# A change to a kernel

A Trainium2 kernel in Tile. Each change is traced through the code before it is run; then its result is given, and at the end why.

## The inputs

The reference program's inputs, by name, type and shape:

~~~text
x: float32 [8, 512, 256]
ctx_1024: float32 [8, 64, 256]
mask_BxSxS2_ik1: int32 [8, 512, 64]
L0_attn_W_q: float32 [256, 256]
L0_attn_W_k: float32 [256, 256]
L0_attn_W_v: float32 [256, 256]
L0_attn_W_o: float32 [256, 256]
L0_attn_W_down_kv: float32 [256, 64]
L0_attn_W_up_k: float32 [64, 256]
L0_attn_W_up_v: float32 [64, 256]
L0_ffn_W_exp: float32 [256, 1024]
L0_ffn_b_exp: float32 [1024]
L0_ffn_up_weights: float32 [10, 512, 2, 2]
L0_ffn_up_bias: float32 [1024]
L0_ffn_down_weights: float32 [10, 512, 2, 2]
L0_ffn_W_con: float32 [1024, 256]
L0_ffn_b_con: float32 [256]
L0_ffn_down_bias: float32 [256]
L1_attn_wq: float32 [1024, 256]
L1_attn_w_kv_down: float32 [128, 256]
L1_attn_w_k_up: float32 [1024, 128]
L1_attn_w_v_up: float32 [1024, 128]
L1_attn_wo: float32 [256, 1024]
L1_xattn_Wq1: float32 [256, 512]
L1_xattn_Wk1: float32 [256, 512]
L1_xattn_Wv1: float32 [256, 512]
L1_xattn_Wk2: float32 [256, 512]
L1_xattn_Wv2: float32 [256, 512]
L1_xattn_Wo: float32 [512, 256]
L1_xattn_bo: float32 [256]
L1_ffn_gamma: float32 [256]
L1_ffn_beta: float32 [256]
L1_ffn_router_w: float32 [8, 256]
L1_ffn_W1: float32 [8, 256, 1024]
L1_ffn_W2: float32 [8, 1024, 256]
~~~

## The kernel

This version passes the check below. Parts that the changes do not touch are left out, as marked.

~~~python
from contextlib import ExitStack, contextmanager
from functools import partial
import numpy as np
import concourse.bass as bass
import concourse.tile as tile
from concourse import mybir
from concourse._compat import with_exitstack
from concourse.masks import make_identity
F32 = mybir.dt.float32
I32 = mybir.dt.int32
AF = mybir.ActivationFunctionType
ALU = mybir.AluOpType
AX = mybir.AxisListType
PSUM = bass.MemoryType.PSUM
P = 128
S = 512
D = 256
S2 = 64
NT = S // P
KC = D // P
NEG = -1.0e30
LN_EPS = 1e-5
PE = mybir.EngineType.PE
ALL = {PE, mybir.EngineType.Activation, mybir.EngineType.DVE, mybir.EngineType.Pool}
SLOT = 2048
TILES = 2
def _pipeline(units, stages, later=None, pieces=1):
    units = list(units)
# ... lines 29 to 33 left out
        for _ in range(pieces):
# ... lines 35 to 39 left out
def decoder_kernel(ctx: ExitStack, tc: tile.TileContext, a: dict, out: bass.AP):
    nc = tc.nc
    NB = a["x"].shape[0]
    NE = a["mo_w1"].shape[0]
    REGION = NB * S
    ETILES = REGION // P
# ... lines 46 to 49 left out
    const = ctx.enter_context(tc.tile_pool(name="const", bufs=1))
    ring = ctx.enter_context(tc.tile_pool(name="ring", bufs=8))
    work = ctx.enter_context(tc.tile_pool(name="work", bufs=2))
    pp = {}
    @contextmanager
    def psum(name, s, t, o):
        pool_of = partial(tc.tile_pool, space=PSUM, reuse_waits="tile")
# ... lines 57 to 63 left out
    def phase(name):
        return tc.tile_pool(name=name, bufs=2, side="right", reuse_waits="tile")
    def slot(name):
        return ring.tile([P, SLOT], F32, tag="slot", name=name)
    def s_tile(name):
        return pp["s"].tile([P, 2, 512], F32, tag="s", name=name)
    def t_tile(name):
        return pp["t"].tile([P, 4, P], F32, tag="t", name=name)
    def o_tile(name):
        return pp["o"].tile([P, 512], F32, tag="o", name=name)
    def u_tile(name):
        return t_tile(name).rearrange("p i n -> p (i n)") if pp["one"] else o_tile(name)
    n_evac = [0]
    def evac(dst, src):
        n_evac[0] += 1
        if n_evac[0] % 2:
            dve.tensor_copy(dst, src)
        else:
            act.copy(dst, src)
    ident = const.tile([P, P], F32, name="ident")
    make_identity(nc, ident)
    mhalf = const.tile([P, NT], F32, name="mhalf")
# ... lines 86 to 97 left out
    xs = [const.tile([P, NT, D], F32, name=f"x{b}") for b in range(NB)]
# ... lines 99 to 147 left out
    def transposed(dst, src, width=D):
        for c in range(width // P):
            t = t_tile("tT")
# ... lines 151 to 153 left out
    def x_transposed(b):
        xT = work.tile([P, KC, S], F32, tag="xT", name="xT")
        transposed(xT, xs[b])
        return xT
    def norm_tiles():
        return [work.tile([P, NT, n], F32, tag=tag, name=tag) for tag, n in (("st", 6), ("mv", 2))]
    def statistics(norm, r, tiles):
        st, mv = norm
        for i in tiles:
            dve.bn_stats(st[:, i, :], r[:, i, :])
            dve.bn_aggr(mv[:, i, :], st[:, i, :])
# ... lines 165 to 169 left out
        ve = work.tile([P, NT], F32, tag="ve", name="ve")
        rs = work.tile([P, NT], F32, tag="rs", name="rs")
        dve.tensor_scalar(ve, mv[:, :, 1], LN_EPS, None, ALU.add)
        pool.tensor_tensor(rs, ve, mhalf, ALU.pow)
        def scaling(held=lambda instruction: instruction):
# ... lines 175 to 189 left out
    def r_tile():
        return work.tile([P, NT, D], F32, tag="r", name="r", bufs=1)
    def project_and_norm(b, lhs, w, n, plus, later=None):
        r = r_tile()
        def piece(i2):
            o = u_tile("o_out").rearrange("p (i n) -> p i n", i=2)
            for j in range(2):
                i = 2 * i2 + j
                for c in range(n):
                    pe.matmul(
                        o[:, j, :],
                        lhsT=lhs[:, c, i * P : (i + 1) * P],
                        rhs=w[:, c, :],
                        start=(c == 0),
                        stop=(c == n - 1),
                    )
            dve.tensor_tensor(r[:, 2 * i2 : 2 * i2 + 2, :], o, plus[:, 2 * i2 : 2 * i2 + 2, :], ALU.add)
            if i2 == NT // 2 - 1:
                normed(xs[b], r)
        for i2 in range(NT // 2):
            if later is None:
                piece(i2)
            else:
                later.append(partial(piece, i2))
    def p_tile(n=S, bufs=3):
        return ph.tile([P, 2, n], F32, tag="p", name="p", bufs=bufs)
    def pt_tile(bufs=2):
        return ph.tile([P, 2, NT, P], F32, tag="pt", name="pt", bufs=bufs)
    def col(name, n):
        return work.tile([P, n], F32, tag=name, name=name, bufs=4)
    def masked_softmax(s, p, m, n, scale, sums, at):
        nm = col("nm", 2)
        for j in range(2):
            dve.tensor_tensor_reduce(
                out=p[:, j, 0:n],
                in0=s[:, j, 0:n],
                in1=m,
                scale=-scale,
                scalar=3.0e38,
                op0=ALU.add,
                op1=ALU.min,
                accum_out=nm[:, j : j + 1],
            )
        for j in range(2):
            act.activation(
                p[:, j, 0:n], p[:, j, 0:n], AF.Exp,
                bias=nm[:, j : j + 1], scale=-1.0, accum_out=sums[:, at + j : at + j + 1],
            )
    def probs_transposed(p, pt, n):
        for j in range(2):
            t = t_tile("tP")
# ... lines 241 to 243 left out
    def butterfly_ops(bfly, bias_row, ahead=4):
# ... lines 245 to 275 left out
        waiting, coefs, last = [], 0, None
        for fetch, run, mult in stages():
            waiting.append((fetch and fetch(), run, mult))
            coefs += fetch is not None
            while coefs == ahead:
                w, run, mult = waiting.pop(0)
# ... lines 282 to 285 left out
        for w, run, mult in waiting:
# ... lines 287 to 289 left out
    live = {}
    def nothing(*_):
        pass
    def l0_prepare(b):
        def turn(c):
            if c == 0:
                live["xT", b] = work.tile([P, KC, S], F32, tag="xT", name="xT")
            t = t_tile("tT")
            for i in range(NT):
                pe.transpose(t[:, i, :], xs[b][:, i, c * P : (c + 1) * P], ident)
            act.copy(live["xT", b][:, c, :], t.rearrange("p i n -> p (i n)"))
        def latent():
            xT = live["xT", b]
            latT = work.tile([P, S], F32, tag="lat", name="lat")
            o = t_tile("o_lat").rearrange("p i n -> p (i n)")
            for k in range(KC):
                pe.matmul(o, lhsT=wlat[:, k, :], rhs=xT[:, k, :], start=(k == 0), stop=(k == KC - 1))
            act.copy(latT, o)
            live["lat", b] = latT
        def values(half):
            latT = live["lat", b]
# ... lines 311 to 327 left out
        act.activation(k, s, AF.Identity, bias=aug)
# ... lines 329 to 344 left out
    def l0_maxima(b, g, i):
# ... lines 346 to 348 left out
        pairs = [s_tile("s_sc") for _ in range(2)]
# ... lines 350 to 352 left out
        def most(heads):
            for h in heads:
                dve.tensor_tensor_reduce(
# ... lines 356 to 358 left out
                    scale=1.0,
# ... lines 360 to 362 left out
                    accum_out=mx[:, i, h : h + 1],
                )
        def diagonals():
            for h in range(4):
                dve.tensor_scalar(
# ... lines 368 to 373 left out
                    accum_out=unread[:, h : h + 1],
# ... lines 375 to 395 left out
        live[name, b, g] = t
    def l0_probs(b, g, kt):
# ... lines 398 to 401 left out
        heads = [(s2[h // 2][:, h % 2, :], h, slice(32 * h, 32 * h + 32)) for h in range(4)]
# ... lines 403 to 411 left out
        for s in s2:
            pt = ph.tile([P, 2, S], F32, tag="pt", name="pt", bufs=2)
# ... lines 414 to 452 left out
    def l0_output(b):
        made = {}
        def turn(c):
            if c == 0:
                if b == NB - 1:
                    made["aT"] = work.tile([P, KC, S], F32, tag="xT", name="aT")
                else:
                    made["aT"] = ph.tile([P, KC, S], F32, tag="aT", name="aT", bufs=1)
            aT = made["aT"]
            t = t_tile("tT")
            for i in range(NT):
                pe.transpose(t[:, i, :], live["att", b][:, i, c * P : (c + 1) * P], ident)
            act.copy(aT[:, c, :], t.rearrange("p i n -> p (i n)"))
        def product(i2):
            if i2 == 0:
                made["r"], made["norm"] = r_tile(), norm_tiles()
            aT, r = made["aT"], made["r"]
            o = t_tile("o_out").rearrange("p (j i) n -> p j (i n)", j=2)
            for j in range(2):
                i = 2 * i2 + j
                for c in range(KC):
                    pe.matmul(
                        o[:, j, :], lhsT=aT[:, c, i * P : (i + 1) * P], rhs=wo0[:, c, :], start=(c == 0), stop=(c == KC - 1)
                    )
            dve.tensor_tensor(r[:, 2 * i2 : 2 * i2 + 2, :], o, xs[b][:, 2 * i2 : 2 * i2 + 2, :], ALU.add)
            if b == NB - 1:
                statistics(made["norm"], r, (2 * i2, 2 * i2 + 1))
                if i2 == 1:
                    normed(xs[b], r, on_act=True, then=ends, norm=made["norm"])
        def scaled_parts():
# ... lines 483 to 492 left out
            ve = work.tile([P, NT], F32, tag="ve", name="ve")
            rs = work.tile([P, NT], F32, tag="rs", name="rs")
# ... lines 495 to 503 left out
    with tc.tile_pool(name="bfly", bufs=1, side="right") as bfly, phase("l0_self") as ph, psum("a", 3, 1, 1):
# ... lines 505 to 514 left out
        units = [(b, g) for b in range(NB) for g in range(4)]
# ... lines 516 to 518 left out
        with tc.manual_schedule(engines=ALL):
            turn0, turn1, latent, values0, values1 = l0_prepare(0)
# ... lines 521 to 547 left out
            output, parts = None, iter(())
            for n, (b, g) in enumerate(units):
# ... lines 550 to 552 left out
                ahead = units[n + 3] if n + 3 < len(units) else None
                after = units[n + 1] if n + 1 < len(units) else None
                if g == 0:
                    before = l0_prepare(b + 1) if b + 1 < NB else [nothing] * 5
                turn0, turn1, latent, values0, values1 = before
                turned0, turned1, product0, product1, scaled_parts = output or [nothing] * 4 + [None]
# ... lines 559 to 586 left out
                for kt in range(NT):
                    rest = l0_maxima(*maxima.pop(0)) if maxima else [nothing, nothing]
# ... lines 589 to 613 left out
                    if kt == 2 and n and g == 0:
                        output = l0_output(b - 1)
# ... lines 616 to 633 left out
    wqT = slot("wqT").rearrange("p (c n) -> p c n", c=KC)
    kd_ku = slot("kd_ku")
    wkdT = kd_ku[:, 0:256].rearrange("p (c n) -> p c n", c=KC)
    wkuT = kd_ku[:, 256:1280]
    wvuT = slot("vu")[:, 0:1024]
    tabs = slot("tabs")
    cs = tabs[:, 0:1024].rearrange("p (t n) -> p t n", t=2)
    causal = tabs[:, 1024:1536]
    def weights_of_layer_1():
# ... lines 643 to 649 left out
        sp.dma_start(out=causal, in_=a["causal"])
    def turned_x(b, xT=None):
        if xT is None:
            xT = work.tile([P, KC, S], F32, tag="xT", name="xT")
        for c in range(KC):
            t = t_tile("tT")
            for i in range(NT):
                pe.transpose(t[:, i, :], xs[b][:, i, c * P : (c + 1) * P], ident)
            act.copy(xT[:, c, :], t.rearrange("p i n -> p (i n)"))
        return xT
    def l0x_keys(b):
        bd = ph.tile([P, KC, 8, S2], F32, tag="bd", name="bd")
        for c in range(KC):
            pool.tensor_tensor(
                bd[:, c],
                ctxT[:, c, b * S2 : (b + 1) * S2].unsqueeze(1).to_broadcast([P, 8, S2]),
                hmask.unsqueeze(2).to_broadcast([P, 8, S2]),
# ... lines 667 to 670 left out
        bias = ph.tile([P, NT, S2], F32, tag="bias", name="bias")
        dve.tensor_scalar(bias, mi, 1.0, 4.0e9, ALU.subtract, ALU.mult)
        live["bd", b], live["bias", b] = bd, bias
    def l0x_scores(b, i):
        xT, bd, bias = live["xT", b], live["bd", b], live["bias", b]
        if i == 0:
            live["sums", b] = ph.tile([P, NT, 16], F32, tag="sums", name="sums")
        ss = [s_tile("s_xs") for _ in range(2)]
        for c in range(KC):
            for r in range(4):
                quarter = slice(32 * r, 32 * r + 32)
                pe.matmul(
                    ss[r // 2][:, r % 2, c * P : (c + 1) * P],
                    lhsT=xT[quarter, c, i * P : (i + 1) * P],
# ... lines 685 to 689 left out
        mx = col("mx16", 16)
        for j, s in enumerate(ss):
            dve.tensor_tensor(
                p[:, 8 * j : 8 * j + 8].rearrange("p (r h) k -> p r h k", r=2),
                s[:, :, 0 : 2 * P].rearrange("p r (h k) -> p r h k", k=S2),
                bias[:, i, :].unsqueeze(1).unsqueeze(1).to_broadcast([P, 2, 4, S2]),
# ... lines 696 to 698 left out
        pool.tensor_tensor(p, p, mx.unsqueeze(2).to_broadcast([P, 16, S2]), ALU.subtract)
        live["p", b, i] = p
    def l0x_exps(b, i):
        act.activation(live["p", b, i], live["p", b, i], AF.Exp, scale=0.25)
    def l0x_sums(b, i):
        dve.tensor_reduce(live["sums", b][:, i, :], live["p", b, i], AX.X, ALU.add)
    def l0x_transposes(b, i):
        pf = live.pop(("p", b, i)).rearrange("p h k -> p (h k)")
        if i == 0:
            live["pt", b] = ph.tile([P, 8, S], F32, tag="pt", name="pt", bufs=1)
        pt = live["pt", b]
        for c in range(2):
            t = t_tile("tP")
            for h in range(4):
                pe.transpose(t[:, h, :], pf[:, (4 * c + h) * P : (4 * c + h + 1) * P], ident)
            act.copy(pt[:, 4 * c : 4 * c + 4, i * P : (i + 1) * P], t)
    def l0x_values(b):
        pt = live.pop(("pt", b))
        s = s_tile("s_xpv")
        for c in range(KC):
            for r in range(4):
                pe.matmul(
                    s[32 * r : 32 * r + 32, c, :],
                    lhsT=v2[b % 2][:, 4 * c + r, :],
                    rhs=pt[:, 2 * r + c, :],
# ... lines 724 to 727 left out
        for c in range(KC):
            act.copy(oT[:, c, :], s[:, c, :])
        live["oT", b] = oT
        if b + 2 < NB:
            l0x_context(b + 2)
    def l0x_context(b):
        for j in range(2):
            sp.dma_start(
                out=v2[b % 2][64 * j : 64 * (j + 1), :, 16 * j : 16 * (j + 1)],
                in_=a["ctx"][b * S2 : (b + 1) * S2, :].rearrange("k (h two n) -> k h two n", two=2, n=16)[:, :, j, :],
            )
    def l0x_back(b):
        oT, sums = live.pop(("oT", b)), live.pop(("sums", b))
        rsum = ph.tile([P, NT, 16], F32, tag="rsum16", name="rsum16")
        for i in range(NT):
            dve.reciprocal(
                rsum[:, i, :].rearrange("p (c r e) -> p c r e", c=KC, r=4),
                sums[:, i, :].rearrange("p (r c e) -> p c r e", c=KC, r=4),
            )
        rx = ph.tile([P, NT, D], F32, tag="rx", name="rx", bufs=1)
        for i2 in range(2):
            t = t_tile("tO")
            for j in range(2):
                i = 2 * i2 + j
                for c in range(KC):
                    pe.transpose(t[:, 2 * j + c, :], oT[:, c, i * P : (i + 1) * P], ident)
            two = slice(2 * i2, 2 * i2 + 2)
            dve.tensor_tensor(
                rx[:, two, :].rearrange("p i (h n) -> p (i h) n", n=16),
                t.rearrange("p i (h n) -> p (i h) n", n=16),
                rsum[:, two, :].rearrange("p i h -> p (i h)").unsqueeze(2).to_broadcast([P, 32, 16]),
                ALU.mult,
            )
            (pool if b else dve).tensor_tensor(rx[:, two, :], rx[:, two, :], xs[b][:, two, :], ALU.add)
        normed(xs[b], rx, on_act=True, then=backs)
    pieces, backs, ends, pluses = [], [], [], []
    def ffn(b):
        xT = turned_x(b, ph.tile([P, KC, S], F32, tag="xF", name="xF", bufs=1))
        made = {}
        def up(f):
            s = o_tile("s_h") if f % 2 else t_tile("s_h").rearrange("p i n -> p (i n)")
            for c in range(KC):
                pe.matmul(
                    s,
                    lhsT=wup[:, c, f * P : (f + 1) * P],
                    rhs=xT[:, c, :],
# ... lines 774 to 776 left out
            act.activation(gates[f], s, AF.Gelu, bias=upb[:, f : f + 1])
        def plus():
            made["xb"] = work.tile([P, NT, D], F32, tag="att", name="xb")
            pool.tensor_tensor(made["xb"], xs[b], dnb.unsqueeze(1).to_broadcast([P, NT, D]), ALU.add)
        def down(n):
            if n == 0:
                made["r"] = r_tile()
            xb, r = made["xb"], made["r"]
            i, half = n // 2, n % 2
            i2, j = i // 2, i % 2
            if j == 0 and half == 0:
                made["o"] = (t_tile("o_out").rearrange("p i n -> p (i n)") if i2 else o_tile("o_out")).rearrange(
                    "p (i n) -> p i n", i=2
                )
            for f in range(4 * half, 4 * half + 4):
                pe.matmul(
                    made["o"][:, j, :],
# ... lines 794 to 800 left out
            two = slice(2 * i2, 2 * i2 + 2)
            dve.tensor_tensor(r[:, two, :], made["o"], xb[:, two, :], ALU.add)
            if i2 == 1:
                normed(xs[b], r, on_act=True, then=ends)
        pluses.append(plus)
        pieces.extend(partial(up, f) for f in range(8))
        pieces.extend(partial(down, n) for n in range(2 * NT))
    with phase("l0_context_ffn") as ph, tc.manual_schedule(engines=ALL):
# ... lines 809 to 813 left out
        live["xT", 0] = turned_x(0)
# ... lines 815 to 818 left out
        def wdn_piece(f):
            t = t_tile("tW")
            for j in range(4):
                pe.transpose(t[:, j, :], wdnT[:, j % 2, (f + j // 2) * P : (f + j // 2 + 1) * P], ident)
            act.copy(wdn[:, f : f + 2, :].rearrange("p f n -> p (f n)"), t.rearrange("p j n -> p (j n)"))
        steps_ = [(b, i) for b in range(NB) for i in range(NT)]
        turn0, turn1, product0, product1, _ = unfinished
        def some(n):
            for _ in range(n):
                if pieces:
                    pieces.pop(0)()
        def run(queue):
            if queue:
                queue.pop(0)()
        for n, aside in enumerate((None, turn0, turn1, product0)):
# ... lines 834 to 837 left out
        for n in range(NT):
            l0x_sums(*steps_[n])
            l0x_transposes(*steps_[n])
        l0x_keys(1)
        live["xT", 1] = turned_x(1)
        l0x_values(0)
        for f in range(0, 8, 2):
            wdn_piece(f)
        l0x_scores(*steps_[NT])
        l0x_back(0)
        product1()
        l0x_exps(*steps_[NT])
        run(backs)
        ffn(0)
        run(pluses)
        for n in range(NT + 1, len(steps_) + 3):
            b, i = n // NT, n % NT
            early = b == 1 or n == 2 * NT
            if i == 2 and b > 1:
                run(backs)
            if n < len(steps_):
                l0x_scores(b, i)
            if n <= len(steps_):
                l0x_sums(*steps_[n - 1])
                l0x_transposes(*steps_[n - 1])
            if i == 1:
                run(ends)
            if i == 1 and b > 1:
                l0x_back(b - 1)
            some(2)
            if i == 0:
                l0x_values(b - 1)
            if n < len(steps_):
                l0x_exps(b, i)
            if i == 2 and b + 1 < NB:
                live["xT", b + 1] = turned_x(b + 1)
            some(1 if early else 2)
            if i == 0 and b + 1 < NB:
                l0x_keys(b + 1)
            elif i == 1 and b == 1:
                l0x_keys(b + 1)
            if i == 3:
                run(pluses)
            if i == 2 and b > 1:
                ffn(b - 1)
        run(pluses)
        run(ends)
        while pieces:
            run(pieces)
        run(ends)
    turned = slot("turned").rearrange("p (two j n) -> p two j n", two=2, j=2)
    woT1 = slot("woT1").rearrange("p (c n) -> p c n", c=8)
    sp.dma_start(out=woT1, in_=rows(a["at_woT"]))
    def big_tile(name, bufs=1):
        return ph.tile([P, 8, S], F32, tag="big", name=name, bufs=bufs)
    dram = ctx.enter_context(tc.tile_pool(name="dram", bufs=1, space=bass.MemoryType.DRAM))
    rows_in = dram.tile([NE * REGION, ROW], F32, name="rows_in")
    total = dram.tile([NB * S + P, D], F32, name="total")
    keep = ctx.enter_context(tc.tile_pool(name="routing", bufs=1))
    inumbers = keep.tile([P, NB * NT + NE], I32, name="inumbers")
    numbers = keep.tile([P, NB * NT + NE], F32, name="numbers")
    tokens_at = keep.tile([P, NB * NT + 1], F32, name="tokens_at")
    pool.iota(inumbers[:, 0 : NB * NT + 1], pattern=[[P, NB * NT + 1]], base=0, channel_multiplier=1)
    dve.tensor_copy(tokens_at, inumbers[:, 0 : NB * NT + 1])
    zero = keep.tile([P, ROW], F32, name="zero")
    pool.memset(zero, 0.0)
    dve.tensor_copy(zero[:, D + NE : D + NE + 1], tokens_at[:, NB * NT : NB * NT + 1])
# ... lines 905 to 985 stand in the diff
    def l1_transposes(b, c, m):
# ... lines 987 to 1009 stand in the diff
            n = 0
            for k, block in enumerate(l1_blocks(m)):
                cols = slice(block[0][0] * P, (block[-1][0] + 1) * P)
                for j in range(2):
                    pe.matmul(
                        o[64 * j : 64 * (j + 1), cols],
                        lhsT=v[:, k, 64 * j : 64 * (j + 1)],
                        rhs=pt[:, j, n : n + len(block), :].rearrange("p k n -> p (k n)"),
                        start=(k == 0),
# ... lines 1019 to 1056 stand in the diff
    wq1 = q1_k1[:, 0:1024].rearrange("p (c n) -> p c n", c=KC)
    wk1 = q1_k1[:, 1024:2048].rearrange("p (c n) -> p c n", c=KC)
    wv1 = v1_k2[:, 0:1024].rearrange("p (c n) -> p c n", c=KC)
    wk2 = v1_k2[:, 1024:2048].rearrange("p (c n) -> p c n", c=KC)
    wv2 = v2_o[:, 0:1024].rearrange("p (c n) -> p c n", c=KC)
    wo1 = v2_o[:, 1024:2048].rearrange("p (c n) -> p c n", c=4)
    for dst, name in ((wk2, "xa_wk2"), (wv2, "xa_wv2"), (wq1, "xa_wq1"), (wk1, "xa_wk1"), (wv1, "xa_wv1"), (wo1, "xa_wo")):
        sp.dma_start(out=dst, in_=rows(a[name]))
    NC2 = NB * S2
    HALF = (S + S2) // 2
    k2 = slot("k2").rearrange("p (c n) -> p c n", c=4)
    pts = [[slot("pt").rearrange("p (k n) -> p k n", k=NT) for _ in range(2)] for _ in range(2)]
    for c in range(4):
        o = u_tile("o_k2")
        for kc in range(KC):
            pe.matmul(
                o[:, 0:NC2],
                lhsT=wk2[:, kc, c * P : (c + 1) * P],
                rhs=ctxT[:, kc, :],
                start=(kc == 0),
                stop=(kc == KC - 1),
            )
        evac(k2[:, c, 0:NC2], o[:, 0:NC2])
    def l1x_context_values(b):
        o = t_tile("o_v2").rearrange("p i n -> p (i n)")
        for kc in range(KC):
            pe.matmul(o, lhsT=ctxT[:, kc, b * S2 : (b + 2) * S2], rhs=wv2[:, kc, :], start=(kc == 0), stop=(kc == KC - 1))
        both = work.tile([P, S], F32, tag="lat", name="both")
        act.copy(both, o)
        for n in range(2):
            vx = vxs[(b + n) % 4]
            for j in range(2):
                heads = [t.rearrange("p (h two n) -> p h two n", two=2, n=S2)[:, :, j, :] for t in (vx, both)]
                sp.dma_start(out=heads[0][S2 * j : S2 * (j + 1)], in_=heads[1][S2 * n : S2 * (n + 1)])
    def l1x_share(b):
        live["xT", b] = work.tile([P, KC, S], F32, tag="xT", name="xT")
        for c in range(KC):
            t = t_tile("tT")
            for i in range(NT):
                pe.transpose(t[:, i, :], xs[b][:, i, c * P : (c + 1) * P], ident)
            act.copy(live["xT", b][:, c, :], t.rearrange("p i n -> p (i n)"))
    def l1x_project(b, c, what):
        xT = live["xT", b]
        cols = slice(c * P, (c + 1) * P)
        o = o_tile("o_qkv")
        if what < 2:
            for kc in range(KC):
                pe.matmul(o, lhsT=(wq1, wk1)[what][:, kc, cols], rhs=xT[:, kc, :], start=(kc == 0), stop=(kc == KC - 1))
        if what == 0:
            q = ph.tile([P, S], F32, tag="q", name="q")
            act.mul(q, o, 0.125)
            live["q", b, c] = q
        elif what == 1:
            k = ph.tile([P, S + 2 * S2], F32, tag="k", name="k")
            act.copy(k[:, S2 : S2 + S], o)
            for h, at in ((0, S2 + S), (64, 0)):
                dve.tensor_copy(k[h : h + 64, at : at + S2], k2[h : h + 64, c, b * S2 : (b + 1) * S2])
            live["k", b, c] = k
        else:
            for j in range(NT):
                for kc in range(KC):
                    pe.matmul(
                        o[:, j * P : (j + 1) * P],
                        lhsT=xT[:, kc, j * P : (j + 1) * P],
                        rhs=wv1[:, kc, cols],
                        start=(kc == 0),
                        stop=(kc == KC - 1),
                    )
            v = ph.tile([P, NT, P], F32, tag="vc", name="vc", bufs=3)
            act.copy(v.rearrange("p j n -> p (j n)"), o)
            live["v", b, c] = v
    def l1x_scores(b, c, i):
        q, k = live["q", b, c], live["k", b, c]
        p = p_tile(S + S2, bufs=4)
        sums = col("sums", 4)
        nm = col("nm", 2)
        ss = [s_tile("s_sc")[:, :, 0:HALF] for _ in range(2)]
        for t in range(2):
            for j, s in enumerate(ss):
                h = 64 * j
                at = S2 * (1 - j) + HALF * t
                pe.matmul(
                    s[:, t, :], lhsT=q[h : h + 64, i * P : (i + 1) * P], rhs=k[h : h + 64, at : at + HALF], start=True, stop=True
                )
        for j, s in enumerate(ss):
            dve.tensor_reduce(nm[:, j : j + 1], s, AX.XY, ALU.max, negate=True)
        live["s", b, c, i] = ss, p, sums, nm
    def l1x_exps(b, c, i):
        ss, p, sums, nm = live.pop(("s", b, c, i))
        for j, s in enumerate(ss):
            act.activation(
                p[:, j, :].rearrange("p (t n) -> p t n", t=2), s, AF.Exp, bias=nm[:, j : j + 1], accum_out=sums[:, j : j + 1]
            )
        live["p", b, c, i] = p, sums
    def l1x_scaling(b, c, i):
        p, sums = live["p", b, c, i]
        scaled(p, sums, S + S2)
    def l1x_transposes(b, c, i, meanwhile):
        p, _ = live.pop(("p", b, c, i))
        p = p.rearrange("p j n -> p (j n)")
        if i == 0:
            live["pt", b, c] = pts[c % 2], ph.tile([P, S], F32, tag="pt2", name="pt2")
        pt, pt2 = live["pt", b, c]
        t = t_tile("tP2")[:, 0, :]
        pe.transpose(t, p[:, S : S + P], ident)
        act.copy(pt2[:, i * P : (i + 1) * P], t)
        meanwhile()
        for j, copy in ((0, dve.tensor_copy), (1, act.copy)):
            t = t_tile("tP")
            for k in range(NT):
                pe.transpose(t[:, k, :], p[:, (S + P) * j + k * P : (S + P) * j + (k + 1) * P], ident)
            copy(pt[j][:, :, i * P : (i + 1) * P], t)
    def l1x_values(b, c):
        o = o_tile("o_pv")
        pt, pt2 = live.pop(("pt", b, c))
        v, vx = live.pop(("v", b, c)), vxs[b % 4]
        for k in range(NT):
            for j in range(2):
                pe.matmul(
                    o[64 * j : 64 * (j + 1)], lhsT=v[:, k, 64 * j : 64 * (j + 1)], rhs=pt[j][:, k, :], start=(k == 0), stop=False
# ... lines 1177 to 1180 left out
        if c == 0:
            live["aT", b] = big_tile("aT")
        act.copy(live["aT", b][:, c, :], o)
    def l1x_out(b):
        made = {}
        def halves_of(dst, src, norm, two):
            st, mv = norm
            for i in range(2 * two, 2 * two + 2):
                dve.bn_stats(st[:, i, :], src[:, i, :])
                dve.bn_aggr(mv[:, i, :], st[:, i, :])
            if two:
                ve, rs = [work.tile([P, NT], F32, tag=n, name=n) for n in ("ve", "rs")]
                dve.tensor_scalar(ve, mv[:, :, 1], LN_EPS, None, ALU.add)
                pool.tensor_tensor(rs, ve, mhalf, ALU.pow)
                return rs
        def fresh():
            return work.tile([P, NT, 6], F32, tag="st", name="st"), work.tile([P, NT, 2], F32, tag="mv", name="mv")
        def scale(dst, src, norm, rs, two):
            for i in range(2 * two, 2 * two + 2):
                dve.tensor_scalar(dst[:, i, :], src[:, i, :], norm[1][:, i, 0:1], rs[:, i : i + 1], ALU.subtract, ALU.mult)
        def plus():
            made["xb"], made["norm"] = work.tile([P, NT, D], F32, tag="att", name="xb"), fresh()
            pool.tensor_tensor(made["xb"], xs[b], bo1.unsqueeze(1).to_broadcast([P, NT, D]), ALU.add)
        def product(i2):
            if i2 == 0:
                made["r"] = r_tile()
            aT, r = live["aT", b], made["r"]
            o = t_tile("o_out").rearrange("p (i m) n -> p i (m n)", i=2)
            for j in range(2):
                i = 2 * i2 + j
                for c in range(4):
                    pe.matmul(o[:, j, :], lhsT=aT[:, c, i * P : (i + 1) * P], rhs=wo1[:, c, :], start=(c == 0), stop=(c == 3))
            two = slice(2 * i2, 2 * i2 + 2)
            dve.tensor_tensor(r[:, two, :], o, made["xb"][:, two, :], ALU.add)
            made["rs"] = halves_of(xs[b], r, made["norm"], i2)
        def first_scaling(two):
            scale(xs[b], made["r"], made["norm"], made["rs"], two)
            if two == 0:
                made["norm2"] = fresh()
            made["rs2"] = halves_of(None, xs[b], made["norm2"], two)
        def second_scaling(two):
            if two == 0:
                live["z", b] = keep.tile([P, NT, ROW], F32, tag="zr", name="z")
            z = live["z", b]
            scale(z[:, :, 0:D], xs[b], made["norm2"], made["rs2"], two)
            if two == 1:
                dve.tensor_scalar(xs[b], xs[b], 2.0, None, ALU.mult)
                sp.dma_start(out=total[b * S : (b + 1) * S, :].rearrange("(i p) d -> p i d", p=P), in_=xs[b])
        return [plus] + [partial(f, n) for f in (product, first_scaling, second_scaling) for n in range(2)]
# ... lines 1230 to 1249 left out
    def e_tile(name):
        return work.tile([P, NT, NE], F32, tag=name, name=name, bufs=1)
    def e_col(name):
        return work.tile([P, NT], F32, tag=name, name=name, bufs=1)
    def over_e(c):
        return c.unsqueeze(2).to_broadcast([P, NT, NE])
    def over_i(c):
        return c.unsqueeze(1).to_broadcast([P, NT, NE])
    def route_transposes(b):
        z = live["z", b]
        xnT = work.tile([P, KC, S], F32, tag="xT", name="xnT")
        for c in range(KC):
            t = t_tile("tZ")
            for i in range(NT):
                pe.transpose(t[:, i, :], z[:, i, c * P : (c + 1) * P], ident)
            act.activation(
# ... lines 1266 to 1268 left out
                bias=gb[:, 1, c : c + 1],
                scale=gb[:, 0, c : c + 1],
            )
        live["xnT", b] = xnT
    def route_odds(b):
        xnT = live.pop(("xnT", b))
        o = u_tile("o_r")[:, 0 : NT * NE].rearrange("p (i e) -> p i e", e=NE)
# ... lines 1276 to 1286 left out
        dve.tensor_tensor(pr, o, over_e(top), ALU.subtract)
        act.activation(pr, pr, AF.Exp, scale=1.0 / 1.5)
# ... lines 1289 to 1302 left out
    def route_picks(b):
        pr = live["pr", b]
        rest = e_tile("rest")
        picks = [greatest(e_tile("pick0"), pr)]
        live["picks", b] = picks, rest
        dve.scalar_tensor_tensor(rest, picks[0], -2.0, pr, ALU.mult, ALU.add)
    def route_seconds(b):
        pr, (picks, rest) = live.pop(("pr", b)), live.pop(("picks", b))
        picks.append(greatest(e_tile("pick1"), rest))
# ... lines 1312 to 1321 left out
        tiles = picked.rearrange("p i e -> p (i e)")
# ... lines 1323 to 1346 left out
    def passed(dst, c, less, every, op):
        at = steps[:, 0 : ETILES : every]
# ... lines 1349 to 1391 left out
    LATE = DOUBLES - EARLY
# ... lines 1393 to 1404 left out
    def late_blocks():
        tiles, pairs, cum, more = e_vec("tiles"), e_vec("pairs"), e_vec("cum2"), e_vec("more")
# ... lines 1407 to 1422 left out
        order, singles = [], list(range(LATE, n - 1))
# ... lines 1424 to 1430 left out
    def moe_load(n, into):
        at, _, size = where[n]
# ... lines 1433 to 1443 left out
    def moe_pre(n):
# ... lines 1445 to 1448 left out
        for c in range(KC):
            for i in range(size):
                pe.transpose(t[:, size * c + i, :], xr[:, i, c * P : (c + 1) * P], ident)
            act.activation(
# ... lines 1453 to 1455 left out
                bias=gb[:, 1, c : c + 1],
                scale=gb[:, 0, c : c + 1],
            )
        live["xnT", n] = xnT
    def moe_up(n):
        size = where[n][2]
        _, w1, _, _ = live["load", n]
# ... lines 1463 to 1480 left out
    def moe_down(n):
        _, mine, size = where[n]
        h = live.pop(("h", n))
        xr, _, w2, cells = live.pop(("load", n))
# ... lines 1485 to 1515 left out
    with phase("l1_context") as ph, tc.manual_schedule(engines=ALL):
# ... lines 1517 to 1523 left out
        for what in range(3):
            l1x_project(0, 0, what)
        for n in range(len(steps_) + NT):
# ... lines 1527 to 1540 left out
            elif n >= NT:
                pb, pc = steps_[n - NT][:2]
                l1x_values(pb, pc)
                if pc == 3 and pb < NB - 1:
# ... lines 1545 to 1548 left out
                    ats = list(range(len(after)))
                    if pb == NB - 2:
                        ats = [0, 1, 2, 3, 3, 4, 4, 5, 6, 7, 7, 8, 9, 10, 11]
# ... lines 1552 to 1580 left out
    ph = ctx.enter_context(phase("l1_experts"))
# ... lines 1582 to 1588 left out
    halves = [h for _ in range(NB // 2) for h in slot("last").rearrange("p (b i d) -> b p i d", b=2, i=NT)]
# ... lines 1590 to 1593 left out
        normed(y, halves[b], on_act=True)
        act.dma_start(out=out[b].rearrange("(p i) d -> p i d", p=P), in_=y)
def _shape_constants():
# ... lines 1597 to 1606 left out
    causal = np.zeros((P, S), f)
# ... lines 1608 to 1673 left out
~~~

## The check

Each version is built for the chip and then run in the instruction-level simulator with its race detector on. The run must end, and the outputs must be finite and agree with the reference within bounds. A version can fail by a data race, a semaphore race, a deadlock, NaN or inf, wrong values, a read of memory that it has not written, or a refusal by the build. The simulator fills memory that was never written with NaN and refuses most reads of bytes that still belong to an earlier tile. Tile gives a tile its slot at its first write; tiles of one tag take their slots in the order in which the code first writes them, while other ready work may be reordered; a deadlock over slots is found when the kernel is built.

## Change 1, to the kernel above

~~~diff
--- before.py
+++ after.py
@@ -905,81 +905,111 @@
     fills = rows_in.rearrange("(n r p) d -> n p r d", p=P, r=NT)
     for n in range(NE * REGION // (NT * P)):
         sp.dma_start(out=fills[n], in_=zero.unsqueeze(1).to_broadcast([P, NT, ROW]))
-    def l1_prepare(b, c):
-        cols = slice(c * P, (c + 1) * P)
-        def turn():
-            live["xT", b] = x_transposed(b)
-        def latent():
-            xT = live["xT", b]
-            latT = work.tile([P, S], F32, tag="lat", name="lat")
-            o = u_tile("o_lat")
-            for k in range(KC):
-                pe.matmul(o, lhsT=wkdT[:, k, :], rhs=xT[:, k, :], start=(k == 0), stop=(k == KC - 1))
-            evac(latT, o)
-            live["lat", b] = latT
-        def q_and_k():
-            xT, latT = live["xT", b], live["lat", b]
-            s = s_tile("s_q")
-            for kc in range(KC):
-                pe.matmul(s[:, 0, :], lhsT=wqT[:, kc, cols], rhs=xT[:, kc, :], start=(kc == 0), stop=(kc == KC - 1))
-            pe.matmul(s[:, 1, :], lhsT=wkuT[:, cols], rhs=latT, start=True, stop=True)
-            qk = ph.tile([P, 2, S], F32, tag="qk", name="qk", bufs=3)
-            other = turned[:, c % 2]
-            dve.tensor_tensor(qk, s, cs[:, 0, :].unsqueeze(1).to_broadcast([P, 2, S]), ALU.mult)
-            dve.tensor_tensor(other, s, cs[:, 1, :].unsqueeze(1).to_broadcast([P, 2, S]), ALU.mult)
-            for h in range(0, P, 32):
-                g = h ^ 32
-                pool.dma_start(out=qk[h : h + 32], in_=other[g : g + 32], accum_op=ALU.add)
-            live["qk", b, c] = qk
-        def v():
-            latT = live["lat", b]
-            t = t_tile("t_v")
-            for j in range(NT):
-                pe.matmul(t[:, j, :], lhsT=latT[:, j * P : (j + 1) * P], rhs=wvuT[:, cols], start=True, stop=True)
-            v = ph.tile([P, NT, P], F32, tag="vc", name="vc", bufs=3)
-            act.copy(v, t)
-            qk = live.pop(("qk", b, c))
-            live["qkv", b, c] = qk[:, 0, :], qk[:, 1, :], v
-        return ([turn, latent] if c == 0 else []) + [q_and_k, v]
+    def l1_turn(b, c):
+        if c == 0:
+            live["xT", b] = work.tile([P, KC, S], F32, tag="xT", name="xT")
+        t = t_tile("tT")
+        for i in range(NT):
+            pe.transpose(t[:, i, :], xs[b][:, i, c * P : (c + 1) * P], ident)
+        act.copy(live["xT", b][:, c, :], t.rearrange("p i n -> p (i n)"))
+    def l1_latent(b):
+        xT = live["xT", b]
+        latT = work.tile([P, S], F32, tag="lat", name="lat")
+        o = t_tile("o_lat").rearrange("p i n -> p (i n)")
+        for k in range(KC):
+            pe.matmul(o, lhsT=wkdT[:, k, :], rhs=xT[:, k, :], start=(k == 0), stop=(k == KC - 1))
+        act.copy(latT, o)
+        live["lat", b] = latT
+    def l1_query(b, c):
+        s = live["qk_of", b, c] = s_tile("s_q")
+        for kc in range(KC):
+            pe.matmul(
+                s[:, 0, :],
+                lhsT=wqT[:, kc, c * P : (c + 1) * P],
+                rhs=live["xT", b][:, kc, :],
+                start=(kc == 0),
+                stop=(kc == KC - 1),
+            )
+    def l1_key(b, c):
+        s = live["qk_of", b, c]
+        pe.matmul(s[:, 1, :], lhsT=wkuT[:, c * P : (c + 1) * P], rhs=live["lat", b], start=True, stop=True)
+    def l1_rope(b, c):
+        s = live.pop(("qk_of", b, c))
+        qk = ph.tile([P, 2, S], F32, tag="qk", name="qk")
+        other = turned[:, c % 2]
+        dve.tensor_tensor(other, s, cs[:, 1, :].unsqueeze(1).to_broadcast([P, 2, S]), ALU.mult)
+        dve.tensor_tensor(qk, s, cs[:, 0, :].unsqueeze(1).to_broadcast([P, 2, S]), ALU.mult)
+        for h in range(0, P, 32):
+            g = h ^ 32
+            pool.dma_start(out=qk[h : h + 32], in_=other[g : g + 32], accum_op=ALU.add)
+        live["qk", b, c] = qk
+    def l1_v(b, c):
+        latT = live["lat", b]
+        t = t_tile("t_v")
+        for j in range(NT):
+            pe.matmul(
+                t[:, j, :], lhsT=latT[:, j * P : (j + 1) * P], rhs=wvuT[:, c * P : (c + 1) * P], start=True, stop=True
+            )
+        v = ph.tile([P, NT, P], F32, tag="vc", name="vc")
+        act.copy(v, t)
+        live["v", b, c] = v
     units = [(b, c) for b in range(NB) for c in range(8)]
-    pieces_of = {u: l1_prepare(*u) for u in units}
     GROUPS = ((0, 1), (2,), (3,))
+    BEHIND = (1, 2, 0)
+    TILES_OF = [(m, i) for m in range(3) for i in GROUPS[m]]
     def scaled(p, sums, n):
         rsum = col("rsum", 4)
         dve.reciprocal(rsum[:, 0:2], sums[:, 0:2])
         for j in range(2):
             dve.tensor_scalar(p[:, j, 0:n], p[:, j, 0:n], rsum[:, j : j + 1], None, ALU.mult)
-    put_off = []
-    def l1_scores(b, c, m):
-        q, k, _ = live["qkv", b, c]
-        s = s_tile("s_sc")
-        width = sum(i + 1 for i in GROUPS[m]) * P
-        p = ph.tile([P, 2, width], F32, tag=f"p{m}", name="p")
-        sums = col("sums", 4)
-        at = 0
-        for i in GROUPS[m]:
-            n = (i + 1) * P
-            for j in range(2):
-                h = 64 * j
-                pe.matmul(
-                    s[:, j, at : at + n],
-                    lhsT=q[h : h + 64, i * P : (i + 1) * P],
-                    rhs=k[h : h + 64, 0:n],
-                    start=True,
-                    stop=True,
-                )
-            at += n
-        at = 0
-        for g, i in enumerate(GROUPS[m]):
-            n = (i + 1) * P
-            masked_softmax(
-                s[:, :, at : at + n], p[:, :, at : at + n], causal[:, S - n : S], n, 1.0 / 8.0, sums, 2 * g
-            )
-            scaled(p[:, :, at : at + n], sums[:, 2 * g : 2 * g + 2], n)
-            at += n
-        live["p", b, c, m] = p
+    def starts(m):
+        return [sum(k + 1 for k in GROUPS[m] if k < i) * P for i in GROUPS[m]]
+    def l1_scores(b, c):
+        qk = live["qk", b, c]
+        for m in range(3):
+            if m == 0:
+                ss = [t_tile("s_sc").rearrange("p i n -> p (i n)") for _ in range(2)]
+            else:
+                s = s_tile("s_sc")
+                ss = [s[:, j, :] for j in range(2)]
+            p = live["p", b, c, m] = ph.tile([P, 2, sum(i + 1 for i in GROUPS[m]) * P], F32, tag=f"p{m}", name="p")
+            for i, at in zip(GROUPS[m], starts(m)):
+                n = (i + 1) * P
+                for j in range(2):
+                    h = 64 * j
+                    pe.matmul(
+                        ss[j][:, at : at + n],
+                        lhsT=qk[h : h + 64, 0, i * P : (i + 1) * P],
+                        rhs=qk[h : h + 64, 1, 0:n],
+                        start=True,
+                        stop=True,
+                    )
+                live["s", b, c, i] = [s[:, at : at + n] for s in ss], p[:, :, at : at + n], col("sums", 2), col("nm", 2)
+        del live["qk", b, c]
+    def l1_maxima(b, c, i):
+        ss, p, _, nm = live["s", b, c, i]
+        for j in range(2):
+            dve.tensor_tensor_reduce(
+                out=p[:, j, :],
+                in0=ss[j],
+                in1=causal[:, S - (i + 1) * P : S],
+                scale=-1.0 / 8.0,
+                scalar=3.0e38,
+                op0=ALU.add,
+                op1=ALU.min,
+                accum_out=nm[:, j : j + 1],
+            )
+    def l1_exps(b, c, i, heads=(0, 1)):
+        _, p, sums, nm = live["s", b, c, i]
+        for j in heads:
+            act.activation(
+                p[:, j, :], p[:, j, :], AF.Exp, bias=nm[:, j : j + 1], scale=-1.0, accum_out=sums[:, j : j + 1]
+            )
+    def l1_scaling(b, c, i):
+        _, p, sums, _ = live.pop(("s", b, c, i))
+        scaled(p, sums, (i + 1) * P)
     def l1_blocks(m):
-        ats = [sum(j + 1 for j in GROUPS[m] if j < i) for i in GROUPS[m]]
+        ats = [at // P for at in starts(m)]
         return [
             [(i, at + k) for i, at in zip(GROUPS[m], ats) if k <= i] for k in range(GROUPS[m][-1] + 1)
         ]
@@ -987,23 +1017,14 @@
         p = live.pop(("p", b, c, m))
         pt = pt_tile(bufs=3)
         order = [at for block in l1_blocks(m) for _, at in block]
-        for j in range(2):
-            t = t_tile("tP")
+        ts = [t_tile("tP") for _ in range(2)]
+        for j, t in enumerate(ts):
             for n, at in enumerate(order):
                 pe.transpose(t[:, n, :], p[:, j, at * P : (at + 1) * P], ident)
-            act.copy(pt[:, j, 0 : len(order), :], t[:, 0 : len(order), :])
         live["pt", b, c, m] = pt
-    def out_done(b, c, o, w, n, plus, then=None):
-        if c == 0:
-            live["aT", b] = big_tile("aT")
-        aT = live["aT", b]
-        evac(aT[:, c, :], o)
-        if c == n - 1:
-            project_and_norm(b, aT, w, n, plus(), put_off)
-            if then:
-                then(b)
+        return [partial(act.copy, pt[:, j, 0 : len(order), :], t[:, 0 : len(order), :]) for j, t in enumerate(ts)]
     def l1_values(b, c):
-        _, _, v = live.pop(("qkv", b, c))
+        v = live.pop(("v", b, c))
         o = o_tile("o_pv")
         for m in BEHIND:
             pt = live.pop(("pt", b, c, m))
@@ -1019,38 +1040,117 @@
                         stop=(k == GROUPS[m][-1]),
                     )
                 n += len(block)
-        out_done(b, c, o, woT1, 8, lambda: xs[b])
-    BEHIND = (1, 2, 0)
-    with phase("l1_self") as ph, tc.manual_schedule(engines={PE}):
-        for u, what in ((0, 0), (0, 0), (0, 0), (0, 0), (1, 0)):
-            pieces_of[units[u]].pop(what)()
-        for at in range(len(units) + 1):
-            this = units[at] if at < len(units) else None
-            before = units[at - 1] if at else None
+        if c == 0:
+            live["aT", b] = big_tile("aT")
+        return partial(act.copy, live["aT", b][:, c, :], o)
+    def l1_out(b):
+        made = {}
+        def product(i2):
+            if i2 == 0:
+                made["r"], made["norm"] = r_tile(), norm_tiles()
+            aT = live["aT", b]
+            o = t_tile("o_out").rearrange("p (j i) n -> p j (i n)", j=2)
+            for j in range(2):
+                i = 2 * i2 + j
+                for c in range(8):
+                    pe.matmul(o[:, j, :], lhsT=aT[:, c, i * P : (i + 1) * P], rhs=woT1[:, c, :], start=(c == 0), stop=(c == 7))
+            made["o"] = o
+        def added(i2):
+            two = slice(2 * i2, 2 * i2 + 2)
+            dve.tensor_tensor(made["r"][:, two, :], made["o"], xs[b][:, two, :], ALU.add)
+            statistics(made["norm"], made["r"], (2 * i2, 2 * i2 + 1))
+            if i2 == 1:
+                ve, rs = [work.tile([P, NT], F32, tag=n, name=n) for n in ("ve", "rs")]
+                dve.tensor_scalar(ve, made["norm"][1][:, :, 1], LN_EPS, None, ALU.add)
+                pool.tensor_tensor(rs, ve, mhalf, ALU.pow)
+                made["rs"] = rs
+        def scale(i2):
+            for i in (2 * i2, 2 * i2 + 1):
+                dve.tensor_scalar(
+                    xs[b][:, i, :],
+                    made["r"][:, i, :],
+                    made["norm"][1][:, i, 0:1],
+                    made["rs"][:, i : i + 1],
+                    ALU.subtract,
+                    ALU.mult,
+                )
+        return [
+            ((partial(product, 0), partial(added, 0)), (partial(product, 1), partial(added, 1))),
+            ((nothing, partial(scale, 0)), (nothing, nothing)),
+            ((nothing, partial(scale, 1)), (nothing, nothing)),
+        ]
+    with phase("l1_self") as ph, tc.manual_schedule(engines=ALL):
+        for c in range(KC):
+            l1_turn(0, c)
+        l1_latent(0)
+        for u in units[:2]:
+            l1_query(*u)
+            l1_key(*u)
+            l1_rope(*u)
+        output, kept = [], nothing
+        for n in range(len(units) + 1):
+            this = units[n] if n < len(units) else None
+            behind = units[n - 1] if n else None
+            ahead = units[n + 2] if n + 2 < len(units) else None
+            over = this and this[1] == 5 and this[0] + 1 < NB
+            (product0, rest0), (product1, rest1) = output.pop(0) if output else [(nothing, nothing)] * 2
+            copies = [nothing, nothing]
             if this:
-                b, c = this
-                shared = pieces_of[b + 1, 0] if c == 5 and b + 1 < NB else []
-                l1_scores(*this, 1)
-                l1_scores(*this, 2)
-                if shared:
-                    shared.pop(0)()
-                if at + 1 < len(units):
-                    pieces_of[units[at + 1]].pop()()
-                if at + 2 < len(units):
-                    pieces_of[units[at + 2]].pop(-2)()
-            if before:
-                for m in BEHIND:
-                    l1_transposes(*before, m)
+                l1_scores(*this)
+            kept()
             if this:
-                if shared:
-                    shared.pop(0)()
-                if put_off:
-                    put_off.pop(0)()
-                l1_scores(*this, 0)
-            if before:
-                l1_values(*before)
-        while put_off:
-            put_off.pop(0)()
+                l1_maxima(*this, 0)
+                l1_exps(*this, 0)
+                l1_maxima(*this, 1)
+                l1_exps(*this, 1)
+                l1_maxima(*this, 2)
+                l1_exps(*this, 2, (0,))
+            if behind:
+                copies = l1_transposes(*behind, 1)
+            copies[0]()
+            if this:
+                l1_maxima(*this, 3)
+                l1_exps(*this, 2, (1,))
+            copies[1]()
+            if over:
+                for c in range(KC):
+                    l1_turn(this[0] + 1, c)
+            if ahead:
+                l1_query(*ahead)
+            if this:
+                l1_exps(*this, 3)
+                l1_scaling(*this, 0)
+                l1_scaling(*this, 1)
+            if over:
+                l1_latent(this[0] + 1)
+            if ahead:
+                l1_key(*ahead)
+            if this:
+                l1_scaling(*this, 2)
+            if behind:
+                for copy in l1_transposes(*behind, 2):
+                    copy()
+            if ahead:
+                l1_rope(*ahead)
+            if this:
+                l1_v(*this)
+                l1_scaling(*this, 3)
+            product0()
+            if behind:
+                for copy in l1_transposes(*behind, 0):
+                    copy()
+            rest0()
+            product1()
+            if behind:
+                kept = l1_values(*behind)
+                if behind[1] == 7:
+                    output = l1_out(behind[0])
+            rest1()
+        kept()
+        for halves in output:
+            for product, rest in halves:
+                product()
+                rest()
     q1_k1 = slot("q1_k1")
     v1_k2 = slot("v1_k2")
     v2_o = slot("v2_o")
~~~

### Trace

1. The diff, hunk by hunk.
- Hunk 1: `l1_prepare` is split into `l1_turn`, `l1_latent`, `l1_query`, `l1_key`, `l1_rope`, `l1_v`. Tags `qk` and `vc` go from `bufs=3` to the phase default of 2. `o_lat` is taken with `t_tile` instead of `u_tile`. `l1_scores` covers all three groups; group 0 uses two `t` tiles. Softmax is split into maxima, exps and scaling, with `sums` and `nm` per `i`.
- Hunk 2: `l1_transposes` takes both `t` tiles first and returns the two `act.copy` calls as partials. `out_done` is removed.
- Hunk 3: `l1_values` returns its evacuation as `kept`. `l1_out` is new. The schedule becomes manual on `ALL` engines.

2. PSUM counts. The bodies of `psum` and of any later `psum(...)` call are left out. The printed `psum("a", 3, 1, 1)` sums to 3×2 + 1 + 1 = 8 banks, but it belongs to the `l0_self` block. For this phase, `q1`-layer code gives a bound: none of the printed passing code there holds two `t` tiles unread, while `l1x_scores` holds two `s` tiles. The counts of `t` and `s` in `l1_self` are not printed. What the new order demands can still be counted.

3. Demand on tag `t`. In `l1_scores`, PE writes `ss[0][:, 0:128]`, `ss[1][:, 0:128]`, then `ss[0][:, 128:384]`. With one slot, `ss[1]` would wait for the release of `ss[0]`, which has a later PE write, so two slots are needed. Is a third needed? Order in a middle trip:
- `s_sc` ×2, last read by `l1_maxima(1)` on DVE.
- `tP` ×2 for m=1, traced after those maxima, and released by `copies[0]`, `copies[1]`.
- at c=5, `tT`, `tT`, `o_lat`, each copied at once.
- `tP` ×2 for m=2, `t_v`, then `product0`'s `o_out`.
- `o_out` is read in `rest0()`, and between them `l1_transposes(*behind, 0)` takes two more tiles.

With two slots, `o_out` holds A and `ts[0]` takes B. `ts[1]` takes B after the first ACT copy, which depends only on the `ts[0]` transposes, or A after `added(0)` on DVE. The DVE instructions ahead of `added(0)`, the last of them rope and `l1_scaling(3)`, need nothing behind `ts[1]` on PE. Two slots are enough.

4. Demand on tag `s`. Per trip: m=1, m=2, then `s_q`. `l1_scores` writes m=1 and m=2 before `kept()`; their readers are `l1_maxima(2)` and `l1_maxima(3)`. `l1_query` comes after `l1_maxima(*this, 3)`, so `s_q` reuses the slot of m=1. `l1_rope` reads `s_q` in the same trip, before the next `l1_scores`. Two slots serve. The total is 2×2 + 2 + 1 = 7 banks, inside the 8 per partition.

5. Tag `o`. `kept` of trip n runs in trip n+1 after `l1_scores`, well before that trip's `l1_values` writes a new `o_pv`. One slot serves. The last `kept()` follows the loop.

6. Tag `qk`, two slots. The prologue writes qk(0) and qk(1). Trip 0 reads qk(0) in `l1_scores` and then `l1_rope(*ahead)` writes qk(2). At trip n, qk(n) is done and qk(n+1) is live when qk(n+2) is written, which makes two. `turned[:, c % 2]` is rewritten two units later; Tile tracks the DMA reads of it. The four accumulating DMAs hit disjoint partitions 0, 32, 64, 96 of `qk` after its DVE write.

7. Tag `vc`, two slots. Trip n writes v(n) in `l1_v(*this)` while v(n-1) awaits `l1_values(*behind)` later in the same trip. v(n-2) was consumed in trip n-1. `live["v", b, c]` is set one trip before its pop.

8. Tags `p0..p2` and `pt`. p(n) is first written by the maxima while p(n-1) waits for its transposes; p(n-2) was transposed in trip n-1. `pt_tile(bufs=3)` is first written in the order m=1, 2, 0, and `l1_values` reads all three at the end of the trip. Neither exceeds its slots.

9. `sums` and `nm`, `bufs=4`, four of each per trip. `nm` is written for i = 0..3 and read by exps in the same trip. `sums(2)` gets column 0 and column 1 from the two split `l1_exps` calls before `l1_scaling(2)`. All four are released by `l1_scaling(3)`. `scaled` reads `sums[:, 0:2]`, which is the whole `[P, 2]` tile and fully written.

10. Indices. `starts(0)` is [0, 128], width 384; `starts(1)` and `starts(2)` are [0], widths 384 and 512. `ats` is [0, 1], as before. The comprehension's `s` is local to it. Each score matmul has `start=True, stop=True`, so clearing bits in a shared bank leaves finished data intact. The two heads use partitions 0 and 64, different row tiles; the Trainium skill's PSUM page forbids those in one bank at once. Here j=0 and j=1 go to separate `t` tiles, or to separate banks of `s`. The reduce has one PSUM input and the same constants as `masked_softmax`.

11. Batch turnover. At trip (0,5), `l1_turn(1, c)` and `l1_latent(1)` run. The first user is `ahead` = (1,0) at trip (0,6). `ahead` at (0,5) is (0,7), which still reads `live["xT", 0]`, and `lat` 0 is read up to `l1_v(0,7)`; `work` has two slots for both tags. `xs[1]` is unchanged at that time.

12. `aT`, one slot. Trip 8 (behind (0,7)) sets `kept` for column 7 and `output = l1_out(0)`. Trip 9: `kept()` writes `aT[:, 7]`, then `product0` and `product1` read `live["aT", 0]`. `l1_values(1, 0)` allocates the new `aT`, first written by `kept()` in trip 10, after those reads in the traced order. No wait runs backwards.

13. `l1_out`. `o` as "p j (i n)" with j=2 is [128, 2, 256], matching `woT1[:, c, :]` of 2048/8 = 256 columns. `made["o"]` is read by `added(0)` before `product(1)` replaces it. `added(1)` reads `xs[b]` before `scale(0)` and `scale(1)` overwrite it in trips 10 and 11. The formula matches `scale` in `l1x_out`; the body of `normed` is left out. `r` has one slot and is free long before trip 17. For the last batch, `kept()` precedes the tail loop, whose variable `halves` is reassigned before its later use.

14. Forecast. Every slot count followed closes, and every moved read has its writer earlier in the traced order. SBUF use shrinks with `qk` and `vc`. The riskiest new access is the pair `ss = [t_tile("s_sc")... for _ in range(2)]`, which needs two `t` slots; `l1_maxima(*this, 1)` standing before `l1_transposes(*behind, 1)` keeps the demand at two, and the bank sum fits. The printed lines show no fault, so the version should pass. The remaining risk is a slot deadlock at build if the phase has one `t` slot.

Verdict before the run: it passes the check (chance of passing: 66 in 100).

### Result

The version passed the check. It also gave the right result on a Trainium2 chip.

## Why change 1 passed

A near version deadlocked:

~~~text
DeadlockException: Deadlock detected!
Tile q1_k1_18309 (needed by I-18314, InstDMACopy from kernel.py::1161) is waiting for a slot of tag 'slot' of pool 'ring' (bufs=8); all of that tag's slots are held by kd_ku_6956, tabs_6958, turned_9436, v1_k2_18310, v2_o_18311, vu_6957, woT1_9437, wqT_6955.
Tile aT_10826 (needed by I-10855, InstTensorCopy from kernel.py::1101) is waiting for a slot of tag 'big' of pool 'l1_self' (bufs=1); all of that tag's slots are held by aT_9763.
Tile tP_10901 (needed by I-10906, InstMatmult from kernel.py::1023) is waiting for a slot of tag 't' of pool 'ps_tb' (bufs=3); all of that tag's slots are held by tP_10868, tP_10869, tP_10900.
[cut]
~~~

From that version to this one:

~~~diff
--- before.py
+++ after.py
@@ -1076,8 +1076,7 @@
                 )
         return [
-            (partial(product, 0), partial(added, 0)),
-            (partial(product, 1), partial(added, 1)),
-            (nothing, partial(scale, 0)),
-            (nothing, partial(scale, 1)),
+            ((partial(product, 0), partial(added, 0)), (partial(product, 1), partial(added, 1))),
+            ((nothing, partial(scale, 0)), (nothing, nothing)),
+            ((nothing, partial(scale, 1)), (nothing, nothing)),
         ]
     with phase("l1_self") as ph, tc.manual_schedule(engines=ALL):
@@ -1095,5 +1094,5 @@
             ahead = units[n + 2] if n + 2 < len(units) else None
             over = this and this[1] == 5 and this[0] + 1 < NB
-            product, rest = output.pop(0) if output else (nothing, nothing)
+            (product0, rest0), (product1, rest1) = output.pop(0) if output else [(nothing, nothing)] * 2
             copies = [nothing, nothing]
             if this:
@@ -1137,16 +1136,20 @@
                 l1_v(*this)
                 l1_scaling(*this, 3)
-            product()
+            product0()
             if behind:
                 for copy in l1_transposes(*behind, 0):
                     copy()
+            rest0()
+            product1()
+            if behind:
                 kept = l1_values(*behind)
                 if behind[1] == 7:
                     output = l1_out(behind[0])
-            rest()
+            rest1()
         kept()
-        for product, rest in output:
-            product()
-            rest()
+        for halves in output:
+            for product, rest in halves:
+                product()
+                rest()
     q1_k1 = slot("q1_k1")
     v1_k2 = slot("v1_k2")
~~~

The weakest place is `aT`: `big_tile("aT")` has one slot, and the phase now runs under `manual_schedule(engines=ALL)`. The deciding rule comes from the code and the message: a tile's first write waits until every reader of the slot's holder is done, so those readers must not queue behind that write.

For batch 0, `kept()` writes column 7 in trip 9 and first writes the next `aT` in trip 10. `product0()` and `product1()` both run in trip 9, so the slot frees in time.

The near version popped one `(product, rest)` pair per trip, which put `product(1)` late in trip 10. The message fits: `aT_10826`, needed by I-10855 (`kernel.py::1101`, which the diff's line numbers make the `kept()` call in the loop), waits for the slot held by `aT_9763`. The ACT copies that free `t` tiles are traced after `kept()`, so `tP_10868`, `tP_10869` and `tP_10900` stay held. `tP_10901` finds all 3 slots taken, and PE never reaches `product(1)`, the last reader of `aT_9763`. The wait of `q1_k1_18309` is likely a consequence, since `woT1_9437` and the other weights are still held.

The single slot and `kept()` also stand in the passing version; `product1()`, traced in trip 9 and so ahead of the `kept()` of trip 10, protects them. The passing version also gave the right result on a chip.

The trace in hindsight. Step 12 decided it: both products read the old `aT` in trip 9, and the new one is first written in trip 10. Step 14 named the `t` pair as the riskiest access; the near version broke at `aT`.

Steps 2 to 5 rested on left-out `psum` lines. The near version's message gives tag `t` `bufs=3`, one slot more than step 4's 7 banks count, and the pools likely take 2×2 + 3 + 1 = 8. Step 3's "Two slots are enough" is not run. Step 13 matched `scale` without the body of `normed`. The pass settles that doubt and the one about a single `t` slot.

To carry over. When a change spreads deferred work over loop trips under a manual schedule on all engines, find for each one-slot tag the trip of the old tile's last read and the trip of the new tile's first write. The last read must be traced first, or at least not stand behind that write, or behind work that waits for what follows that write on its engine.
